# Wider variance matmuls, one more step of lag in the convolution pipeline, reordered vector and fold products, and re-tuned PE warm-up matmuls

A Trainium2 kernel in raw Bass, reviewed for correctness before it was run.

## The reference

~~~python
import numpy as np
import jax
import jax.numpy as jnp
def _softmax(x, axis=-1):
    return jax.nn.softmax(x, axis=axis)
def _gelu(x):
    return jax.nn.gelu(x, approximate=True)
def _silu(x):
    return jax.nn.silu(x)
def _sigmoid(x):
    return jax.nn.sigmoid(x)
def _layernorm(x, axis=-1, eps=1e-05):
    m = jnp.mean(x, axis=axis, keepdims=True)
    v = jnp.var(x, axis=axis, keepdims=True)
    return (x - m) / jnp.sqrt(v + eps)
def _scatter_add(tgt, idx, src, axis=0):
    return tgt.at[idx].add(src)
def _segment_sum(src, seg, n):
    return jax.ops.segment_sum(src, seg, n)
kernel_name = 'mk_conv_attn_hybrid_d2_conv_nchw256_r2_5ba38e'
def setup_inputs(seed: int=0):
    np.random.seed(seed)
    _w = jnp.asarray
    def _rec_inputs():
        import jax
        import jax.numpy as jnp
        _gk = jax.random.key(seed)
        x = -0.0005207 + 1.001 * jax.random.normal(jax.random.fold_in(_gk, 1), (2, 128, 32, 32), jnp.float32)
        return x
    x = _rec_inputs()
    def _L0_conv_setup():
        import jax, jax.numpy as jnp
        import numpy as np
        KS = 7
        P = 3
        EPS = 1e-05
        def _unfold(xp, H, W, ks):
            i = jnp.arange(H)[:, None, None, None] + jnp.arange(ks)[None, None, :, None]
            j = jnp.arange(W)[None, :, None, None] + jnp.arange(ks)[None, None, None, :]
            return xp[:, :, i, j]
        key = jax.random.key(seed)
        ks = jax.random.split(key, 9)
        B, Cin, Cout, H, W = (2, 128, 128, 32, 32)
        s = 1.0 / np.sqrt(Cin)
        return {'x': jax.random.normal(ks[0], (B, Cin, H, W), dtype=jnp.float32), 'wq': jax.random.normal(ks[1], (Cout, Cin), dtype=jnp.float32) * s, 'bq': jax.random.normal(ks[2], (Cout,), dtype=jnp.float32) * 0.01, 'wk': jax.random.normal(ks[3], (Cout, Cin), dtype=jnp.float32) * s, 'bk': jax.random.normal(ks[4], (Cout,), dtype=jnp.float32) * 0.01, 'wv': jax.random.normal(ks[5], (Cout, Cin), dtype=jnp.float32) * s, 'bv': jax.random.normal(ks[6], (Cout,), dtype=jnp.float32) * 0.01, 'gamma': jnp.ones((Cout,), dtype=jnp.float32), 'beta': jnp.zeros((Cout,), dtype=jnp.float32)}
    _L0_conv_all = _L0_conv_setup()
    _L0_conv_in = {k: v for k, v in _L0_conv_all.items() if k in ('wq', 'bq', 'wk', 'bk', 'wv', 'bv', 'gamma', 'beta')}
    del _L0_conv_all
    def _L1_attn_setup():
        import jax, jax.numpy as jnp
        import numpy as np
        B, N, D, H = (4, 512, 128, 8)
        key = jax.random.key(seed)
        k1, k2, k3 = jax.random.split(key, 3)
        x = jax.random.normal(k1, (B, N, D), dtype=jnp.float32)
        Wqkv = jax.random.normal(k2, (D, 3 * D * H), dtype=jnp.float32) * 0.02
        bqkv = jnp.zeros((3 * D * H,), dtype=jnp.float32)
        W0 = jax.random.normal(k3, (D * H, D), dtype=jnp.float32) * 0.02
        b0 = jnp.zeros((D,), dtype=jnp.float32)
        return {'x': x, 'Wqkv': Wqkv, 'bqkv': bqkv, 'W0': W0, 'b0': b0}
    _L1_attn_all = _L1_attn_setup()
    _L1_attn_in = {k: v for k, v in _L1_attn_all.items() if k in ('Wqkv', 'bqkv', 'W0', 'b0')}
    del _L1_attn_all
    def _L1_ffn_setup():
        import math
        import jax, jax.numpy as jnp
        import numpy as np
        CAPACITY_FACTOR = 1.25
        TOP_K = 2
        LN_EPS = 1e-05
        def _layer_norm(x, gamma, beta):
            mu = jnp.mean(x, axis=-1, keepdims=True)
            var = jnp.var(x, axis=-1, keepdims=True)
            return (x - mu) * jax.lax.rsqrt(var + LN_EPS) * gamma + beta
        key = jax.random.key(seed)
        ks = jax.random.split(key, 4)
        B, S, D, F, E = (8, 2048, 128, 256, 8)
        x = jax.random.normal(ks[0], (B, S, D), dtype=jnp.float32)
        Wr = jax.random.normal(ks[1], (D, E), dtype=jnp.float32) / np.sqrt(D)
        br = jnp.zeros((E,), jnp.float32)
        W1 = jax.random.normal(ks[2], (E, D, F), dtype=jnp.float32) / np.sqrt(D)
        b1 = jnp.zeros((E, F), jnp.float32)
        W2 = jax.random.normal(ks[3], (E, F, D), dtype=jnp.float32) / np.sqrt(F)
        b2 = jnp.zeros((E, D), jnp.float32)
        gamma = jnp.ones((D,), jnp.float32)
        beta = jnp.zeros((D,), jnp.float32)
        return {'x': x, 'Wr': Wr, 'br': br, 'W1': W1, 'b1': b1, 'W2': W2, 'b2': b2, 'gamma': gamma, 'beta': beta}
    _L1_ffn_all = _L1_ffn_setup()
    _L1_ffn_in = {k: v for k, v in _L1_ffn_all.items() if k in ('Wr', 'br', 'W1', 'b1', 'W2', 'b2', 'gamma', 'beta')}
    del _L1_ffn_all
    return {'x': x, 'L0_conv_wq': _L0_conv_in['wq'], 'L0_conv_bq': _L0_conv_in['bq'], 'L0_conv_wk': _L0_conv_in['wk'], 'L0_conv_bk': _L0_conv_in['bk'], 'L0_conv_wv': _L0_conv_in['wv'], 'L0_conv_bv': _L0_conv_in['bv'], 'L0_conv_gamma': _L0_conv_in['gamma'], 'L0_conv_beta': _L0_conv_in['beta'], 'L1_attn_Wqkv': _L1_attn_in['Wqkv'], 'L1_attn_bqkv': _L1_attn_in['bqkv'], 'L1_attn_W0': _L1_attn_in['W0'], 'L1_attn_b0': _L1_attn_in['b0'], 'L1_ffn_Wr': _L1_ffn_in['Wr'], 'L1_ffn_br': _L1_ffn_in['br'], 'L1_ffn_W1': _L1_ffn_in['W1'], 'L1_ffn_b1': _L1_ffn_in['b1'], 'L1_ffn_W2': _L1_ffn_in['W2'], 'L1_ffn_b2': _L1_ffn_in['b2'], 'L1_ffn_gamma': _L1_ffn_in['gamma'], 'L1_ffn_beta': _L1_ffn_in['beta']}
def reference(x, L0_conv_wq, L0_conv_bq, L0_conv_wk, L0_conv_bk, L0_conv_wv, L0_conv_bv, L0_conv_gamma, L0_conv_beta, L1_attn_Wqkv, L1_attn_bqkv, L1_attn_W0, L1_attn_b0, L1_ffn_Wr, L1_ffn_br, L1_ffn_W1, L1_ffn_b1, L1_ffn_W2, L1_ffn_b2, L1_ffn_gamma, L1_ffn_beta):
    import jax
    import jax.numpy as jnp
    def _L0_conv_ref(x, wq, bq, wk, bk, wv, bv, gamma, beta):
        import jax, jax.numpy as jnp
        import numpy as np
        KS = 7
        P = 3
        EPS = 1e-05
        def _unfold(xp, H, W, ks):
            i = jnp.arange(H)[:, None, None, None] + jnp.arange(ks)[None, None, :, None]
            j = jnp.arange(W)[None, :, None, None] + jnp.arange(ks)[None, None, None, :]
            return xp[:, :, i, j]
        B, Cin, H, W = x.shape
        C = wq.shape[0]
        k2 = KS * KS
        q = jnp.einsum('bchw,oc->bohw', x, wq) + bq[None, :, None, None]
        k = jnp.einsum('bchw,oc->bohw', x, wk) + bk[None, :, None, None]
        v = jnp.einsum('bchw,oc->bohw', x, wv) + bv[None, :, None, None]
        pad = ((0, 0), (0, 0), (P, P), (P, P))
        kp = jnp.pad(k, pad)
        vp = jnp.pad(v, pad)
        ku = _unfold(kp, H, W, KS).reshape(B, C, k2, H, W)
        vu = _unfold(vp, H, W, KS).reshape(B, C, k2, H, W)
        frac = jnp.einsum('bchw,bcphw->bhwp', q, ku)
        frac = jnp.where(frac != 0, frac, -jnp.inf)
        attn = jax.nn.softmax(frac, axis=-1)
        out = jnp.einsum('bhwp,bcphw->bchw', attn, vu)
        mean = out.mean(axis=(0, 2, 3), keepdims=True)
        var = out.var(axis=(0, 2, 3), keepdims=True)
        out = (out - mean) * jax.lax.rsqrt(var + EPS)
        out = out * gamma[None, :, None, None] + beta[None, :, None, None]
        return jax.nn.relu(out)
    def _L1_attn_ref(x, Wqkv, bqkv, W0, b0):
        import jax, jax.numpy as jnp
        import numpy as np
        B, N, D, H = (4, 512, 128, 8)
        b, n, d = x.shape
        h = Wqkv.shape[1] // (3 * d)
        qkv = x @ Wqkv + bqkv
        q, k, v = jnp.reshape(qkv, (3, b, n, d, h))
        score = jnp.einsum('bnqh,btqh->bnth', q, k) * d ** (-0.5)
        attn = jax.nn.softmax(score, axis=1)
        av = jnp.einsum('bnnh,bnqh->bnqh', attn, v)
        out = av.reshape(b, n, d * h) @ W0 + b0
        return out
    def _L1_ffn_ref(x, Wr, br, W1, b1, W2, b2, gamma, beta):
        import math
        import jax, jax.numpy as jnp
        import numpy as np
        CAPACITY_FACTOR = 1.25
        TOP_K = 2
        LN_EPS = 1e-05
        def _layer_norm(x, gamma, beta):
            mu = jnp.mean(x, axis=-1, keepdims=True)
            var = jnp.var(x, axis=-1, keepdims=True)
            return (x - mu) * jax.lax.rsqrt(var + LN_EPS) * gamma + beta
        B, S, D = x.shape
        E = Wr.shape[1]
        N = B * S
        K = TOP_K
        logits = jnp.mean(x, axis=1) @ Wr + br
        routing_weights = jax.nn.softmax(logits, axis=-1)
        capacity = float(math.ceil(N * CAPACITY_FACTOR / E))
        expected_loads = routing_weights.sum(axis=0) * (N / B)
        scale = jnp.where(expected_loads > capacity, capacity / expected_loads, 1.0)
        routing_weights = jax.nn.softmax(routing_weights * scale, axis=-1)
        rw_tok = jnp.broadcast_to(routing_weights[:, None, :], (B, S, E)).reshape(N, E)
        top_w, top_i = jax.lax.top_k(rw_tok, K)
        top_w = jax.nn.softmax(top_w, axis=-1)
        xf = x.reshape(N, D)
        h = jax.nn.gelu(jnp.einsum('nd,edf->enf', xf, W1) + b1[:, None, :], approximate=False)
        y = jnp.einsum('enf,efd->end', h, W2) + b2[:, None, :]
        w_dense = jnp.zeros((N, E), x.dtype).at[jnp.arange(N)[:, None], top_i].add(top_w)
        out = jnp.einsum('ne,end->nd', w_dense, y).reshape(B, S, D)
        out = _layer_norm(out + x, gamma, beta)
        return out
    def _gn(v, G=32, eps=1e-05):
        B_, C_, H_, W_ = v.shape
        g = v.reshape(B_, G, C_ // G, H_, W_)
        m = jnp.mean(g, axis=(2, 3, 4), keepdims=True)
        s = jnp.var(g, axis=(2, 3, 4), keepdims=True)
        return ((g - m) / jnp.sqrt(s + eps)).reshape(v.shape)
    def _ln_c(v, eps=1e-06):
        m = jnp.mean(v, axis=1, keepdims=True)
        s = jnp.var(v, axis=1, keepdims=True)
        return (v - m) / jnp.sqrt(s + eps)
    def _ln_t(v, eps=1e-05):
        m = jnp.mean(v, axis=-1, keepdims=True)
        s = jnp.var(v, axis=-1, keepdims=True)
        return (v - m) / jnp.sqrt(s + eps)
    def _to_tokens(v):
        B_, C_, H_, W_ = v.shape
        return v.reshape(B_, C_, H_ * W_).transpose(0, 2, 1)
    def _from_tokens(t, like):
        B_, C_, H_, W_ = like.shape
        return t.transpose(0, 2, 1).reshape(B_, C_, H_, W_)
    x = x + _L0_conv_ref(_gn(x), L0_conv_wq, L0_conv_bq, L0_conv_wk, L0_conv_bk, L0_conv_wv, L0_conv_bv, L0_conv_gamma, L0_conv_beta)
    t = _to_tokens(x)
    t = t + _L1_attn_ref(_ln_t(t), L1_attn_Wqkv, L1_attn_bqkv, L1_attn_W0, L1_attn_b0)
    t = t + _L1_ffn_ref(_ln_t(t), L1_ffn_Wr, L1_ffn_br, L1_ffn_W1, L1_ffn_b1, L1_ffn_W2, L1_ffn_b2, L1_ffn_gamma, L1_ffn_beta)
    x = _from_tokens(t, x)
    return x
_drawn_inputs = setup_inputs
def setup_inputs(seed=0):
    import zlib
    import numpy as np
    out = dict(_drawn_inputs(seed))
    spreads = {'L0_conv_gamma': (1.0, 0.2),
     'L0_conv_beta': (0.0, 0.1),
     'L1_attn_bqkv': (0.0, 2.0),
     'L1_attn_b0': (0.0, 0.269),
     'L1_ffn_br': (0.0, 0.8),
     'L1_ffn_b1': (0.0, 0.397),
     'L1_ffn_b2': (0.0, 0.27),
     'L1_ffn_gamma': (1.0, 0.2),
     'L1_ffn_beta': (0.0, 0.447)}
    factors = {'L0_conv_bq': 3.374,
     'L0_conv_bk': 200.0,
     'L0_conv_bv': 200.0,
     'L1_attn_Wqkv': 64.0,
     'L1_attn_W0': 64.0}
    for name, (base, spread) in spreads.items():
        noise = np.random.default_rng([zlib.crc32(name.encode()), seed]).standard_normal(out[name].shape)
        drawn = base * np.exp(spread * noise) if base else spread * noise
        out[name] = jnp.asarray(drawn.astype(out[name].dtype))
    for name, factor in factors.items():
        out[name] = (out[name] * factor).astype(out[name].dtype)
    return out
~~~

## The kernel before

This version passed the check below.

Parts that the change does not touch are left out, as marked.

~~~python
from contextlib import ExitStack
import concourse.bass as bass
from concourse import mybir
F32 = mybir.dt.float32
BF16 = mybir.dt.bfloat16
F32R = mybir.dt.float32r
U32 = mybir.dt.uint32
ALU = mybir.AluOpType
ACT = mybir.ActivationFunctionType
AX_X = mybir.AxisListType.X
P = 128
NEG = -1.0e30
BIG = 3.0e38
BAND_KEYS = 362
def build(nc, t):
    x_in, out = t["x"], t["out"]
    a_store = nc.dram_tensor("a_store", [t["L1_attn_W0"].shape[0] // P * 8, P], mybir.dt.float32, kind="Internal").ap()
    B, C, H, W = x_in.shape
    HW = H * W
    N = B * HW
    assert C == P and W == 32 and B == 2
    GN_SIZE = C // 32
    BAND = BAND_KEYS
    KEYS = 3 * P
    BLOCKS = HW // P
    RUN = 16
    LINES = HW // RUN
    SHEARED = HW + RUN * RUN
    BUFS = 4
    D = C
    HEADS = t["L1_attn_Wqkv"].shape[1] // (3 * D)
    GROUP_AT = [0]
    for r in range(3):
        GROUP_AT.append(GROUP_AT[-1] + (HW - r + 2) // 3)
    SCORE_SCALE = float(D) ** -0.5
    TILES = HW // P
    PER_IMAGE = TILES
    E = t["L1_ffn_Wr"].shape[1]
    FF = t["L1_ffn_W1"].shape[2]
    FC = FF // P
    TOPK = 2
    CAPACITY = float(-(-N * 1.25 // E))
# ... lines 43 to 55 left out
    with ctx:
        def sb(name, shape, dt=F32):
            return ctx.enter_context(nc.sbuf_tensor(name, shape, dt))
        def sem(name):
            return ctx.enter_context(nc.semaphore(name))
        ps = ctx.enter_context(nc.psum_tensor("ps", [P, 8 * 512], F32))
# ... lines 62 to 77 left out
        NVEC = 8
        NROWS = NVEC + E * FC + E
        NCOLS = NROWS + 3 * HEADS
        cols = sb("cols", [P, NCOLS])
        VEC = {n: cols[:, i:i + 1] for i, n in enumerate(
# ... lines 83 to 96 left out
        with ExitStack() as conv_only:
            conv_k_hi, conv_k_lo = (
                conv_only.enter_context(nc.sbuf_tensor(n, [P, 2, HW], F32R)) for n in ("conv_k_hi", "conv_k_lo"))
# ... lines 100 to 102 left out
        with ExitStack() as image_0_first:
            xs_first = image_0_first.enter_context(nc.sbuf_tensor("xs_first", [P, 4, HW], F32))
# ... lines 105 to 108 left out
        ROWS = N // P
# ... lines 110 to 116 left out
        with ExitStack() as early:
            probs = early.enter_context(nc.sbuf_tensor("probs", [P, BUFS, KEYS], F32))
            probsT = early.enter_context(nc.sbuf_tensor("probsT", [P, BUFS, KEYS], F32))
            conv_q_hi = early.enter_context(nc.sbuf_tensor("conv_q_hi", [P, N], F32R))
            conv_q_lo = early.enter_context(nc.sbuf_tensor("conv_q_lo", [P, N], F32R))
        with ExitStack() as middle:
            kT_hi, kT_lo, qT_hi, qT_lo = (
                middle.enter_context(nc.sbuf_tensor(n, [P, 2, HW], F32R)) for n in ("kT_hi", "kT_lo", "qT_hi", "qT_lo"))
        with ExitStack() as values_phase:
            t1, _, xs = (values_phase.enter_context(nc.sbuf_tensor(n, shape, F32)) for n, shape in (
# ... lines 127 to 136 left out
        with ExitStack() as key_input:
            xk = key_input.enter_context(nc.sbuf_tensor("xk", [P, 2, HW], F32))
        fold = sb("fold", [P, HEADS, 3, D])
        with ExitStack() as conv_mask:
            band = conv_mask.enter_context(nc.sbuf_tensor("band_sb", [P, PER_IMAGE, BAND], BF16))
            wvT = conv_mask.enter_context(nc.sbuf_tensor("wvT", [P, HEADS, 3, C], F32))
        with ExitStack() as image_0_second:
            xs_second = image_0_second.enter_context(nc.sbuf_tensor("xs_second", [P, 4, HW], F32))
# ... lines 145 to 162 left out
        FOLD_BANKS = 3 * HEADS // 4
        FOLD_AT = (6, 7, 1, 2, 6, 7)
        VB_BANK = 0
# ... lines 166 to 203 left out
        LN = [ln_sems(k) for k in range(3)]
# ... lines 205 to 210 left out
        xs_image_0 = sem("xs_image_0")
        ab_ps, xs_sb, xs_used = (sem(n) for n in ("ab_ps", "xs_sb", "xs_used"))
        t1_ready, t1_beta = sem("t1_ready"), sem("t1_beta")
        mb_ready, lg_ps, r_in, r_exp = (sem(n) for n in ("mb_ready", "logits_ps", "r_in", "r_exp"))
        idx_ready, w1_ready, w2_ready = sem("idx_ready"), sem("w1_ready"), sem("w2_ready")
        h_ps, h_full, h_sb, h_lo, y_ps = (sem(n) for n in ("h_ps", "h_full", "h_sb", "h_lo", "y_ps"))
        b2_ps, b2_centred, w2_mean_ready, w2_centred = (sem(n) for n in (
            "b2_ps", "b2_centred", "w2_mean_ready", "w2_centred"))
        xn_hi_ready, xn_lo_ready = sem("xn_hi_ready"), sem("xn_lo_ready")
        last_diagonal = sem("last_diagonal")
        out_ready = [sem(f"out_ready{c}") for c in range(4)]
        LN_PARTS = [((0, 1), (2, 3)), ((0, 1), (2, 3)), ((0, 1), (2,), (3,))]
        ident_of_tiles = ident[:, :].rearrange("p (i n) -> p i n", i=1).broadcast_to([P, 4, P])
        def rstd_of(c):
            return rstd[:, 4 * c:4 * c + 4].rearrange("p (i n) -> p i n", n=1).broadcast_to([P, 4, P])
        CONV_TILES = N // P
        LAG_T, LAG_V = 2, 3
        CONV_STEPS = CONV_TILES + LAG_V
        CHUNKS = HW // 512
        def score_bank(n):
            return n % 3
        def out_bank(n):
            return 3 + n % 3
        def conv_at(step, lag):
            return step - lag if 0 <= step - lag < CONV_TILES else None
        def of_chunk(c):
            return c // CHUNKS, c % CHUNKS * 512
        def shift_at(b, j):
            return bank((j - 1) % 3, 0, 1) if b == 0 else bank(4, j, j + 1)
        FIRST_JOBS = (("k", 0), ("q", 0), ("k", 1))
        STEP_JOB = {0: ("v", 0), 1: ("q", 1), 2: ("v", 1), 4: ("k", 2), 5: ("q", 2), 6: ("k", 3), 7: ("v", 2),
                    9: ("q", 3), 10: ("v", 3)}
        STEP_OF = {job: s for s, job in STEP_JOB.items()}
        JOB_BANK = dict(zip(FIRST_JOBS, (6, 7, 5))) | {job: 6 + n % 2 for n, job in enumerate(STEP_JOB.values())}
        PREVIOUS_IN_BANK = dict(zip(STEP_JOB.values(), FIRST_JOBS[:2] + tuple(STEP_JOB.values())))
# ... lines 246 to 249 left out
        THIRDS = ((0, 22, 0), (22, 43, 2), (43, 64, 1))
        def xs_of_image_0(h):
            return (xs_first, xs_second)[h // 4][:, h % 4, :]
        UNITS = 2 * HEADS
        SLOTS = 4
# ... lines 255 to 266 left out
        EXTRA_AT = {"spread": (1, 4), "biases": (2, 4), "turned": (HEADS + 1, 4)}
        JOBS = [("queries", 0, 0), ("keys", 0, 0)] + [job for u in range(UNITS) for job in unit_jobs(u)]
        JOB_AT = {job: g for g, job in enumerate(JOBS)}
        def job_slot(job):
            return JOB_AT[job] % SLOTS
        SUMS_SLOT = (3, 2)
        block = ctx.enter_context(nc.Block())
        @block.sync
        def _(sp):
# ... lines 276 to 280 left out
            sp.dma_start(wvT[:, :, :, :], t["qkv_weights_T"]).then_inc(wvT_in, 16)
            sp.dma_start(w0[:, :, :], t["L1_attn_W0"].rearrange("(d h) c -> d h c", h=HEADS)).then_inc(w0_in, 16)
            sp.dma_start(x[:, :].rearrange("p (b n) -> p b n", b=2), x_in.rearrange("b c h w -> c b (h w)"))\
                .then_inc(x_in_sem, 16)
# ... lines 285 to 304 left out
        def _(pool):
            g = nc.gpsimd
            count = [0]
            def step(inst):
                inst.then_inc(pool_step, 1)
                count[0] += 1
                pool.wait_ge(pool_step, count[0])
            g.memset(norm_eps[:, :], 1e-5).then_inc(norm_consts, 1)
            step(g.memset(ident[:, :], 0.0))
            g.affine_select(out=ident[:, :], in_=ident[:, :], compare_op=ALU.not_equal, fill=1.0, base=0,
                            pattern=[[-1, P]], channel_multiplier=1).then_inc(ident_made, 1)
            pool.wait_ge(ident_made, 1)
            g.tensor_copy(ident_b[:, :], ident[:, :]).then_inc(consts, 1)
            g.memset(ones[:, :], 1.0).then_inc(consts, 1)
            g.memset(mean_w[:, :], 1.0 / C).then_inc(consts, 1)
            gv = group_w[:, :].rearrange("p (g k) -> p g k", k=GN_SIZE)
            step(g.memset(group_w[:, :], 1.0 / GN_SIZE))
# ... lines 322 to 325 left out
            g.tensor_tensor(apart_w[:, :], ident[:, :], group_w[:, :], ALU.subtract).then_inc(consts, 1)
            g.memset(token_w[:, :], 1.0 / HW).then_inc(norm_consts, 1)
            step(g.memset(head_sel[:, :, :], 0.0))
            for part in range(3):
                inst = g.affine_select(out=head_sel[:, :, :], in_=head_sel[:, :, :], compare_op=ALU.not_equal,
                                       fill=1.0, base=-part * HEADS, pattern=[[-1, HEADS], [0, P]],
                                       channel_multiplier=1)
                if part < 2:
                    step(inst)
                else:
                    inst.then_inc(consts, 1)
            g.memset(probs[:, :, BAND:KEYS], 0.0).then_inc(zeroed, 1)
            g.memset(conv_e[:, :, :], 0.0).then_inc(zeroed, 1)
            pool.wait_ge(conv_w_in, 16)
            pool.wait_ge(gn_rstd, 4)
            g.tensor_scalar(conv_ws[:, 1, 1:3, :], conv_wT[:, 1:3, :], st[:, 23:24], 1.0, ALU.mult, ALU.mult)\
                .then_inc(ws_ready[1], 1)
            g.tensor_scalar(conv_ws[:, 1, 0, :], conv_wT[:, 0, :], st[:, 23:24], -1.0, ALU.mult, ALU.mult)\
                .then_inc(ws_ready[1], 1)
            pool.wait_ge(cols_in, 16)
            g.tensor_scalar(bqkv_q[:, :, :], bqkv[:, :, :], SCORE_SCALE, None, ALU.mult).then_inc(bq_ready, 1)
            pool.wait_ge(bn_aff, 1)
            pool.wait_ge(folded, 2)
            for lo, hi, _ in THIRDS:
                third = conv_e[:, 1, lo * RUN:hi * RUN]
                g.tensor_scalar(third, third, st[:, 30:31], st[:, 31:32], ALU.mult, ALU.add).then_inc(bn_scaled, 1)
            pool.wait_ge(vb_sb, 1)
            for part, (src, rest) in enumerate(((vb, vb_rest), (vb_rest, vb), (vb, None))):
                for copy in range(3):
                    g.tensor_copy(vb3[:, :, part, copy, :], src[:, :, :]).then_inc(vb3_ready, 1)
                pool.wait_ge(vb3_ready, 3 * part + 3)
                if rest is not None:
                    step(g.tensor_tensor(rest[:, :, :], src[:, :, :], vb3[:, :, part, 0, :], ALU.subtract))
            def queries_remainder(u):
                pool.wait_ge(q_full, 3 * u + 3)
                g.tensor_tensor(qT_lo[:, u % 2, :], queries_full, qT_hi[:, u % 2, :].bitcast(F32), ALU.subtract)\
                    .then_inc(q_split, 1)
            for u in range(UNITS):
                queries_remainder(u)
                if u == 4:
                    pool.wait_ge(ffn_in, 64)
                    pool.wait_ge(w2_mean_ready, 2)
                    for e in range(E):
                        g.tensor_tensor(w2[:, e, :, :], w2[:, e, :, :],
                                        w2_mean[:, e, :].rearrange("p (f o) -> p f o", o=1).broadcast_to([P, FC, D]),
                                        ALU.subtract).then_inc(w2_centred, 1)
                if u >= HEADS + 3:
                    for h in range(2 * (u - HEADS - 3), min(2 * (u - HEADS - 3) + 2, HEADS)):
                        pool.wait_ge(a_spread[h], 16)
                        pool.wait_ge(xv_ready, 6)
                        g.tensor_tensor(xs_of_image_0(h), xs_of_image_0(h), xv[:, 0, :], ALU.mult)\
                            .then_inc(xs_image_0, 1)
                if u == 2:
                    pool.wait_ge(LN[0]["out"], 4)
                    for image in range(2):
                        for lo, hi, _, tok in groups(2, image):
                            g.tensor_copy(xv[:, image, lo:hi], xn[:, tok:tok + hi - lo]).then_inc(xv_ready, 1)
            for c in range(4):
                pool.wait_ge(xn_hi_ready, c + 1)
                at = slice(c * 512, (c + 1) * 512)
                g.tensor_tensor(xn_lo[:, at], xn[:, at], xn_hi[:, at].bitcast(F32), ALU.subtract)\
                    .then_inc(xn_lo_ready, 1)
            pool.wait_ge(idx_ready, 2)
            pool.wait_ge(xs_used, UNITS)
            for b in range(2):
                for k in range(TOPK):
# ... lines 392 to 394 left out
                    g.tensor_copy(w1_hi[:, b, k, :], chosen).then_inc(w1_ready, 1)
                    pool.wait_ge(w1_ready, 2 * n + 1)
                    g.tensor_tensor(w1_lo[:, b, k, :], chosen, w1_hi[:, b, k, :].bitcast(F32), ALU.subtract)\
                        .then_inc(w1_ready, 1)
            for c in range(3):
                pool.wait_ge(LN[2]["rstd"], 1 if c < 2 else 2)
                g.tensor_tensor(diagonal[:, c, :].rearrange("p (i n) -> p i n", i=4), ident_of_tiles, rstd_of(c),
                                ALU.mult).then_inc(LN[2]["diagonal"], 1)
            for c in range(3):
                pool.wait_ge(LN[2]["out"], c + 1)
                at = slice(c * 512, (c + 1) * 512)
                g.tensor_tensor(conv_o[:, at], centred[:, at], x1[:, at], ALU.add).then_inc(out_ready[c], 1)
        @block.scalar
        def _(act):
# ... lines 409 to 422 left out
            def group_root(b):
                act.wait_ge(gn_var, b + 1)
                a.activation(st[:, 20 + b:21 + b], bank(3 + b, 2, 3), ACT.Sqrt, bias=norm_eps[:, :])\
                    .then_inc(gn_root, 1)
            act.wait_ge(norm_consts, 1)
            group_square(0)
            group_root(0)
            def take_keys(c):
                b, lo = of_chunk(c)
                act.wait_ge(k_ps, c + 1)
                a.activation(conv_k_hi[:, b, lo:lo + 512], bank(JOB_BANK["k", c]), ACT.Identity,
                             bias=conv_b[:, 1, b:b + 1]).then_inc(k_sb, 1)
            def take_queries(c):
                act.wait_ge(q_ps, c + 1)
                a.activation(conv_q_hi[:, c * 512:(c + 1) * 512], bank(JOB_BANK["q", c]), ACT.Identity,
                             bias=conv_b[:, 0, c // 2:c // 2 + 1]).then_inc(q_sb, 1)
            def take_job(kind, c):
                if kind == "k":
# ... lines 441 to 451 left out
            for s in range(CONV_STEPS):
# ... lines 453 to 463 left out
                if n is not None:
# ... lines 465 to 469 left out
                    a.activation(sheared(b, i), bank(out_bank(n), KEYS, 512).rearrange("p (j r) -> p j r", r=RUN),
                                 ACT.Identity, bias=conv_b[:, 2, b:b + 1]).then_inc(cx_sb, 1)
                if s in STEP_JOB:
                    if STEP_JOB[s] == ("k", CHUNKS):
# ... lines 474 to 482 left out
            act.wait_ge(bn_stats, 1)
            a.activation(st[:, 26:27], st[:, 25:26], ACT.Sqrt, bias=norm_eps[:, :]).then_inc(bn_root, 1)
            act.wait_ge(bn_aff, 1)
            act.wait_ge(folded, 2)
            for lo, hi, _ in THIRDS:
                third = conv_e[:, 0, lo * RUN:hi * RUN]
                a.activation(third, third, ACT.Relu, scale=st[:, 30:31], bias=st[:, 31:32]).then_inc(bn_relu, 1)
            for n in range(2, FOLD_BANKS):
                take_folded(n)
            def square(k, c):
                act.wait_ge(LN[k]["centred"], c + 1)
                a.activation(squares[:, c * 512:(c + 1) * 512], centred[:, c * 512:(c + 1) * 512],
                             ACT.Square).then_inc(LN[k]["square"], 1)
            def root(k, n, var_bank):
                act.wait_ge(LN[k]["var"], n + 1)
                tiles = slice(4 * LN_PARTS[k][n][0], 4 * LN_PARTS[k][n][-1] + 4)
                a.activation(rstd[:, tiles], bank(var_bank, 0, 4 * len(LN_PARTS[k][n])), ACT.Sqrt, bias=norm_eps[:, :])\
                    .then_inc(LN[k]["sqrt"], 1)
            square(0, 0)
            square(0, 1)
            root(0, 0, 7)
            square(0, 2)
            square(0, 3)
            root(0, 1, 0)
            load_table(ACT.Exp)
            act.wait_ge(bq_ready, 1)
            def evacuate_keys(u):
                b, h = unit(u)
                act.wait_ge(job_ps, JOB_AT["keys", u, 0] + 1)
                for lo, hi, j, _ in groups(1, b):
                    a.activation(kT_hi[:, u % 2, lo:hi], slot(job_slot(("keys", u, 0)), lo, hi), ACT.Identity,
                                 bias=bqkv[:, j, h:h + 1]).then_inc(k_hi, 1)
            def evacuate_queries(u):
                b, h = unit(u)
# ... lines 517 to 521 left out
                for dst, signal in ((qT_hi[:, u % 2, :], q_hi), (queries_full, q_full)):
                    for lo, hi, j, _ in groups(0, b):
                        a.activation(dst[:, lo:hi], slot(job_slot(("queries", u, 0)), lo, hi), ACT.Identity,
                                     bias=bqkv_q[:, j, h:h + 1], scale=SCORE_SCALE).then_inc(signal, 1)
            def exponential(u, n):
                col = u * TILES + n
# ... lines 528 to 530 left out
                a.activation(exps[:, n % 2, :], slot(job_slot(("score", u, n))), ACT.Exp,
                             bias=nmax_all[:, col:col + 1], accum_out=sum_all[:, col:col + 1]).then_inc(exp_done, 1)
            def weights_exponential(b):
                act.wait_ge(a_sum, b + 1)
# ... lines 535 to 560 left out
            def add_beta(b):
                act.wait_ge(t1_ready, 3 * b + 3)
                at = slice(b * HW, (b + 1) * HW)
                a.activation(x1[:, at], t1[:, at], ACT.Identity, bias=VEC["L1_ffn_beta"]).then_inc(t1_beta, 1)
            def round_tokens(c):
                act.wait_ge(LN[1]["out"], c + 1)
# ... lines 567 to 597 left out
            def gelu(n):
                b, k = n // 4, n % 2
                act.wait_ge(w2_ready, 4 * (b * TOPK + k) + 1)
                for f in range(FC):
# ... lines 602 to 604 left out
                    a.activation(hid[:, n % 2, f, :], bank(2 * (n % 2) + f), ACT.Gelu,
                                 bias=b1s[:, b, k, f:f + 1]).then_inc(h_full, 1)
                    act.wait_ge(h_full, 2 * n + f + 1)
                    if n >= 2:
# ... lines 609 to 621 left out
        def _(pe):
            mm = nc.tensor.matmul
            def keep_warm(n, count):
                for _ in range(count):
                    mm(bank(n), filler[:, 0:P], filler[:, :], start=True, stop=True)
# ... lines 627 to 637 left out
                    .then_inc(gn_apart, 1)
            def group_variance(b):
                pe.wait_ge(gn_square, b + 1)
                mm(bank(3 + b, 2, 3), group_w[:, :], st[:, 16 + b:17 + b], start=False, stop=True)\
                    .then_inc(gn_var, 1)
            def mean_shift(b, j):
                mm(shift_at(b, j), conv_ws[:, b, j, :], st[:, 18 + b:19 + b],
                   start=True, stop=True).then_inc(cb_ps, 1)
            group_apart(0)
            keep_warm(7, 1)
            group_variance(0)
            keep_warm(7, 2)
            pe.wait_ge(conv_w_in, 16)
            def project_job(kind, c):
                to = JOB_BANK[kind, c]
                if kind == "v":
                    b, lo = of_chunk(c)
                    for k in range(4):
                        last = mm(bank(to, k * P, (k + 1) * P), xk[:, b, lo + k * P:lo + (k + 1) * P],
                                  conv_ws[:, b, 2, :], start=True, stop=True)
                    last.then_inc(v_ps, 1)
                elif kind == "k":
                    b, lo = of_chunk(c)
                    mm(bank(to), conv_ws[:, b, 1, :], xk[:, b, lo:lo + 512], start=True, stop=True)\
                        .then_inc(k_ps, 1)
                else:
                    mm(bank(to), conv_ws[:, c // 2, 0, :], xq[:, c * 512:(c + 1) * 512], start=True, stop=True)\
                        .then_inc(q_ps, 1)
            def taken(kind, c):
                pe.wait_ge({"k": k_lo_sb, "q": q_lo_sb, "v": v_sb}[kind], c + 1)
            pe.wait_ge(ws_ready[0], 1)
            mean_shift(0, 1)
            pe.wait_ge(xk_in[0], 16)
            project_job("k", 0)
            pe.wait_ge(ws_ready[0], 2)
            mean_shift(0, 0)
            project_job("q", 0)
            group_apart(1)
            project_job("k", 1)
            group_variance(1)
            pe.wait_ge(ws_ready[0], 3)
            mean_shift(0, 2)
            def step_job(s):
# ... lines 681 to 683 left out
                if STEP_JOB[s] == ("k", CHUNKS):
                    pe.wait_ge(ws_ready[1], 2)
                    pe.wait_ge(xk_in[1], 16)
                    pe.wait_ge(xq_in[1], 16)
# ... lines 688 to 690 left out
            for s in range(CONV_STEPS):
                n = conv_at(s, 0)
                if n is not None:
# ... lines 694 to 699 left out
                        pe.wait_ge(cm_sb, n - 2)
                    q_at = slice(n * P, (n + 1) * P)
                    first, split = i * P, min(BAND, HW - i * P)
                    mm(bank(score_bank(n), 0, BAND), ident_b[:, :], band[:, i, :], start=True, stop=False,
                       skip_group_check=True)
                    for queries, keys in ((conv_q_hi, conv_k_hi), (conv_q_hi, conv_k_lo), (conv_q_lo, conv_k_hi)):
                        for lo, hi, key in ((0, split, first), (split, BAND, 0)):
                            if lo < hi:
                                last = mm(bank(score_bank(n), lo, hi), queries[:, q_at],
                                          keys[:, b, key:key + hi - lo], start=False,
                                          stop=queries is conv_q_lo, skip_group_check=True)
                    last.then_inc(cs_ps, 1)
                n = conv_at(s, LAG_T)
                if n is not None:
                    if n >= 3:
                        pe.wait_ge(cx_sb, n - 2)
                    if n == 0:
                        pe.wait_ge(cb_sb, 3)
                    if n == 1:
                        pe.wait_ge(cb_sb, 6)
                    if n == 2:
                        taken("k", 1)
                    pe.wait_ge(cn_sb, n + 1)
                    for k in range(3):
                        last = nc.tensor.transpose(bank(out_bank(n), k * P, (k + 1) * P),
                                                   probs[:, n % BUFS, k * P:(k + 1) * P], ident[:, :])
                    last.then_inc(ct_ps, 1)
                n = conv_at(s, LAG_V)
                if n is not None:
                    b, i = n // PER_IMAGE, n % PER_IMAGE
                    taken("v", CHUNKS * b + min((i + 2) // 4, CHUNKS - 1))
                    pe.wait_ge(ct_sb, n + 1)
                    for k in range(3):
                        last = mm(bank(out_bank(n), KEYS, 512), vtok[:, b, (i + k) % BLOCKS, :],
                                  probsT[:, n % BUFS, k * P:(k + 1) * P], start=(k == 0), stop=(k == 2))
                    last.then_inc(co_ps, 1)
                step_job(s)
                if s == 0:
                    pe.wait_ge(ws_ready[1], 2)
                    for j in (1, 0, 2):
                        mean_shift(1, j)
            pe.wait_ge(w0_in, 16)
            pe.wait_ge(cols_in, 16)
            pe.wait_ge(cm_sb, CONV_TILES)
            for h in range(HEADS):
                last = mm(bank(VB_BANK, 3 * h, 3 * h + 3), w0[:, h, :], bqkv[:, :, h], start=True, stop=True)
            last.then_inc(vb_ps, 1)
            mm(bank(VB_BANK, 3 * HEADS, 3 * HEADS + E), mean_w[:, :], b2_all, start=True, stop=True).then_inc(b2_ps, 1)
            def fold_products(n):
                if n >= 4:
                    pe.wait_ge(f_m_sb, n - 3)
                for m in range(4 * n, 4 * n + 4):
                    last = mm(bank(FOLD_AT[n], m % 4 * D, (m % 4 + 1) * D), wvT[:, m // 3, m % 3, :], w0[:, m // 3, :],
                              start=True, stop=True)
                last.then_inc(f_m_ps, 1)
            pe.wait_ge(wvT_in, 16)
            for job in (("q", 2 * CHUNKS - 1), ("v", 2 * CHUNKS - 1)):
                taken(*job)
            for n in range(FOLD_BANKS):
                fold_products(n)
            for signal, count, times in ((bn_root, 1, 3), (bn_aff, 1, 3), (bn_relu, 1, 3), (bn_relu, 2, 2)):
                pe.wait_ge(signal, count)
                keep_warm(5, times)
            def channel_means(k, c, source, name, n):
                mm(bank(n), mean_w[:, :], source[:, c * 512:(c + 1) * 512], start=True, stop=True)\
                    .then_inc(LN[k][name], 1)
            def variances(k, part, n, c):
                chunks = LN_PARTS[k][part]
                pe.wait_ge(LN[k]["square"], c + 1)
                for i in range(4 * c, 4 * c + 4):
                    at = i - 4 * chunks[0]
                    last = mm(bank(n, at, at + 1), squares[:, i * P:(i + 1) * P], mean_w[:, 0:1], start=True, stop=True)
                if c == chunks[-1]:
                    last.then_inc(LN[k]["var"], 1)
            def spread(k, c, n):
                mm(bank(n), ones[:, :], diagonal[:, c, :], start=True, stop=True).then_inc(LN[k]["spread"], 1)
            pe.wait_ge(cx_sb, CONV_TILES)
            pe.wait_ge(x1_ready, 3)
            channel_means(0, 0, x1, "mean", 3)
            channel_means(0, 1, x1, "mean", 4)
            pe.wait_ge(x1_ready, 6)
            channel_means(0, 2, x1, "mean", 5)
            pe.wait_ge(f_m_sb, 5)
            channel_means(0, 3, x1, "mean", 6)
# ... lines 784 to 812 left out
            def project(kind, u):
# ... lines 814 to 816 left out
                for at, n, j, tok in segments(section, b):
                    last = mm(slot(job_slot((kind, u, 0)), at, at + n), wqkv[:, h, j, :], xn[:, tok:tok + n],
                              start=True, stop=True)
                last.then_inc(job_ps, 1)
            def scores(u, tile):
                slot_free(JOB_AT["score", u, tile])
# ... lines 823 to 827 left out
                for half in range(2):
# ... lines 829 to 832 left out
                    last = mm(tgt, keys_lo, qT_hi[:, u % 2, at], start=False, stop=True)
                last.then_inc(job_ps, 1)
            def turn(b, n, signal):
                if b:
                    pe.wait_ge(a3_ready, 6)
                tgt = bank(n, rows=9 * HEADS).bitcast(BF16)
                for i in range(TILES):
                    last = nc.tensor.transpose(tgt[:, i * P:(i + 1) * P],
                                               a3[:, b * TILES + i, :, :, :].rearrange("p q a h -> p (q a h)"),
                                               ident_b[:, :])
                last.then_inc(signal, 1)
            def spread_rest(n):
                pe.wait_ge(LN[0]["diagonal"], 4)
                mm(bank(n), ones[:, :], diagonal[:, 2, :], start=True, stop=True)
                mm(bank(n + 1), ones[:, :], diagonal[:, 3, :], start=True, stop=True).then_inc(job_ps, 1)
            def turn_biases(n):
                pe.wait_ge(vb3_ready, 9)
                for j in range(3):
                    last = nc.tensor.transpose(bank(n, rows=9 * HEADS).bitcast(BF16)[:, j * P:(j + 1) * P],
                                               vb3[:, j, :, :, :].rearrange("p q a h -> p (q a h)"), ident_b[:, :])
                last.then_inc(job_ps, 1)
            pe.wait_ge(wqkv_in, 16)
            pe.wait_ge(LN[0]["out"], 1)
# ... lines 856 to 892 left out
            def broadcast(u):
# ... lines 894 to 896 left out
                for half in range(2):
                    last = mm(slot(u % 2, half * 512, (half + 1) * 512), head_sel[:, h, :],
                              aT[:, b, half * 512:(half + 1) * 512], start=True, stop=True)
                last.then_inc(ab_ps, 1)
            def value_products(u):
                b, h = unit(u)
# ... lines 903 to 907 left out
                for at, n, j, _ in segments(2, b):
                    last = mm(slot(SUMS_SLOT[b], at, at + n), fold[:, h, j, :], scaled[:, at:at + n],
                              start=False, stop=False, skip_group_check=True)
                last.then_inc(xs_used, 1)
            pe.wait_ge(aT_sb, 1)
            pe.wait_ge(exp_done, UNITS * TILES - 3)
# ... lines 914 to 929 left out
                if u == 14:
                    pe.wait_ge(LN[1]["centred"], 2)
                    variances(1, 0, 6, 0)
                    variances(1, 0, 6, 1)
            pe.wait_ge(LN[1]["diagonal"], 1)
            spread(1, 0, 6)
            pe.wait_ge(LN[1]["diagonal"], 2)
            spread(1, 1, 7)
            keep_warm(2, 4)
            pe.wait_ge(t1_ready, 6)
            channel_means(1, 2, t1, "mean", 4)
            channel_means(1, 3, t1, "mean", 5)
            variances(1, 1, 0, 2)
            variances(1, 1, 0, 3)
            def logits(c):
                b = c // 2
                pe.wait_ge(mb_ready, c + 1)
                mm(bank(2, b * E, (b + 1) * E), mbb[:, c, :], wr[:, :], start=c % 2 == 0, stop=False)
            def logit_biases(b):
                return mm(bank(2, b * E, (b + 1) * E), ones[0:1, :], br[:, :], start=False, stop=True)
            keep_warm(2, 2)
            pe.wait_ge(ffn_in, 64)
            logits(0)
            logits(1)
            logit_biases(0)
            pe.wait_ge(LN[1]["diagonal"], 3)
            spread(1, 2, 1)
            pe.wait_ge(LN[1]["diagonal"], 4)
            spread(1, 3, 3)
            keep_warm(0, 4)
            logits(2)
            logits(3)
            logit_biases(1).then_inc(lg_ps, 1)
            keep_warm(0, 4)
            for signal, count, times in ((r_exp, 2, 6), (r_in, 2, 4), (r_exp, 4, 4), (idx_ready, 2, 6)):
                pe.wait_ge(signal, count)
                keep_warm(0, times)
            def hidden(n):
                b, half, k = n // 4, n // 2 % 2, n % 2
                pe.wait_ge(w1_ready, 2 * (b * TOPK + k) + 2)
                pe.wait_ge(xn_lo_ready, n // 2 + 1)
                if n >= 2:
# ... lines 972 to 979 left out
            def outputs(n):
# ... lines 981 to 985 left out
                for f in range(FC):
# ... lines 987 to 991 left out
                    last = mm(tgt, w2_lo[:, b, k, f, :], hid_hi[:, n % 2, f, :], start=False,
                              stop=(k == 1 and f == FC - 1))
                last.then_inc(y_ps, 1)
            hidden(0)
            hidden(1)
            keep_warm(7, 2)
            for n in range(8):
                outputs(n)
                if n + 2 < 8:
                    hidden(n + 2)
                if n in (4, 6):
                    variances(2, 0, 6, n // 2 - 2)
            variances(2, 1, 7, 2)
            keep_warm(3, 3)
            variances(2, 2, 0, 3)
            for c in range(3):
                pe.wait_ge(LN[2]["diagonal"], c + 1)
                spread(2, c, 1 + c)
            pe.wait_ge(last_diagonal, 1)
            spread(2, 3, 4)
        @block.vector
        def _(dve):
            v = nc.vector
            count = [0]
            def step(inst):
                inst.then_inc(dve_step, 1)
                count[0] += 1
# ... lines 1019 to 1028 left out
            def image_rstd(b):
                dve.wait_ge(gn_var, b + 1)
                v.tensor_copy(st[:, 18 + b:19 + b], bank(5 - 2 * b, 0, 1)).then_inc(gn_rstd, 1)
                dve.wait_ge(gn_root, b + 1)
                v.reciprocal(st[:, 22 + b:23 + b], st[:, 20 + b:21 + b]).then_inc(gn_rstd, 1)
            def shift_bias(b, j):
# ... lines 1035 to 1046 left out
            for j, sign in ((1, 1.0), (0, -1.0), (2, 1.0)):
                v.tensor_scalar(conv_ws[:, 0, j, :], conv_wT[:, j, :], st[:, 22:23], sign, ALU.mult, ALU.mult)\
                    .then_inc(ws_ready[0], 1)
            dve.wait_ge(cols_in, 16)
            shift_bias(0, 1)
# ... lines 1052 to 1071 left out
            stats = [0]
            def channel_stats(b, lo, hi, tiles):
                dve.wait_ge(cx_sb, tiles)
                v.bn_stats(bn6[:, stats[0], :], conv_e[:, b, lo:hi]).then_inc(dve_step, 1)
                stats[0] += 1
# ... lines 1077 to 1133 left out
            v.scalar_tensor_tensor(st[:, 31:32], st[:, 30:31], st[:, 27:28], VEC["L0_conv_beta"], ALU.mult, ALU.add)\
                .then_inc(bn_aff, 1)
            dve.wait_ge(vb_ps, 1)
            v.tensor_copy(vb[:, :, :], bank(VB_BANK, 0, 3 * HEADS).rearrange("p (h j) -> p j h", j=3)).then_inc(vb_sb, 1)
            dve.wait_ge(b2_ps, 1)
            v.tensor_tensor(b2c[:, :], b2_all, bank(VB_BANK, 3 * HEADS, 3 * HEADS + E), ALU.subtract)\
                .then_inc(b2_centred, 1)
# ... lines 1141 to 1157 left out
            def reciprocals(k, n):
                dve.wait_ge(LN[k]["sqrt"], n + 1)
                tiles = slice(4 * LN_PARTS[k][n][0], 4 * LN_PARTS[k][n][-1] + 4)
                v.reciprocal(rstd[:, tiles], rstd[:, tiles]).then_inc(LN[k]["rstd"], 1)
            def lay_diagonal(k, c, signal):
                part = [c in chunks for chunks in LN_PARTS[k]].index(True)
# ... lines 1164 to 1391 left out
_INS = ["x", "L0_conv_wq", "L0_conv_bq", "L0_conv_wk", "L0_conv_bk", "L0_conv_wv", "L0_conv_bv",
# ... lines 1393 to 1395 left out
def kernel(**inputs):
# ... lines 1397 to 1402 left out
    for name in _INS:
        a = np.ascontiguousarray(inputs[name])
        arrays[f"in_{name}"] = a
        tensors[name] = nc.dram_tensor(f"in_{name}", a.shape, mybir.dt.from_np(a.dtype), kind="ExternalInput").ap()
    tensors["out"] = nc.dram_tensor("out_0", inputs["x"].shape, F32, kind="ExternalOutput").ap()
# ... lines 1408 to 1437 left out
    for name, a in layouts.items():
        arrays[f"laid_{name}"] = np.ascontiguousarray(a)
        tensors[name] = nc.dram_tensor(f"laid_{name}", a.shape, mybir.dt.from_np(a.dtype), kind="ExternalInput").ap()
# ... lines 1441 to 1444 left out
~~~

## The change

The change aims to keep the PE clock warm and take PE stalls off the critical path. The layer-norm variance matmuls become 64 columns wide, and ScalarE reads one column of each group. The convolution pipeline transposes and applies values one step later. The small bias products are interleaved with the weight-fold products, filler matmuls are added around known waits, and the large Pool memset moves behind the first scaled weights.

~~~diff
--- before.py
+++ after.py
@@ -219,13 +219,14 @@
         xn_hi_ready, xn_lo_ready = sem("xn_hi_ready"), sem("xn_lo_ready")
         last_diagonal = sem("last_diagonal")
         out_ready = [sem(f"out_ready{c}") for c in range(4)]
         LN_PARTS = [((0, 1), (2, 3)), ((0, 1), (2, 3)), ((0, 1), (2,), (3,))]
+        WIDE = 64
         ident_of_tiles = ident[:, :].rearrange("p (i n) -> p i n", i=1).broadcast_to([P, 4, P])
         def rstd_of(c):
             return rstd[:, 4 * c:4 * c + 4].rearrange("p (i n) -> p i n", n=1).broadcast_to([P, 4, P])
         CONV_TILES = N // P
-        LAG_T, LAG_V = 2, 3
+        LAG_T, LAG_V = 3, 4
         CONV_STEPS = CONV_TILES + LAG_V
         CHUNKS = HW // 512
         def score_bank(n):
             return n % 3
@@ -334,8 +335,9 @@
                     step(inst)
                 else:
                     inst.then_inc(consts, 1)
             g.memset(probs[:, :, BAND:KEYS], 0.0).then_inc(zeroed, 1)
+            pool.wait_ge(ws_ready[0], 3)
             g.memset(conv_e[:, :, :], 0.0).then_inc(zeroed, 1)
             pool.wait_ge(conv_w_in, 16)
             pool.wait_ge(gn_rstd, 4)
             g.tensor_scalar(conv_ws[:, 1, 1:3, :], conv_wT[:, 1:3, :], st[:, 23:24], 1.0, ALU.mult, ALU.mult)\
@@ -495,9 +497,10 @@
                              ACT.Square).then_inc(LN[k]["square"], 1)
             def root(k, n, var_bank):
                 act.wait_ge(LN[k]["var"], n + 1)
                 tiles = slice(4 * LN_PARTS[k][n][0], 4 * LN_PARTS[k][n][-1] + 4)
-                a.activation(rstd[:, tiles], bank(var_bank, 0, 4 * len(LN_PARTS[k][n])), ACT.Sqrt, bias=norm_eps[:, :])\
+                a.activation(rstd[:, tiles], bank(var_bank, 0, 4 * len(LN_PARTS[k][n]) * WIDE)[:, ::WIDE],
+                             ACT.Sqrt, bias=norm_eps[:, :])\
                     .then_inc(LN[k]["sqrt"], 1)
             square(0, 0)
             square(0, 1)
             root(0, 0, 7)
@@ -646,8 +649,10 @@
             group_apart(0)
             keep_warm(7, 1)
             group_variance(0)
             keep_warm(7, 2)
+            pe.wait_ge(gn_root, 1)
+            keep_warm(7, 3)
             pe.wait_ge(conv_w_in, 16)
             def project_job(kind, c):
                 to = JOB_BANK[kind, c]
                 if kind == "v":
@@ -708,8 +713,11 @@
                                 last = mm(bank(score_bank(n), lo, hi), queries[:, q_at],
                                           keys[:, b, key:key + hi - lo], start=False,
                                           stop=queries is conv_q_lo, skip_group_check=True)
                     last.then_inc(cs_ps, 1)
+                if s == CONV_TILES:
+                    for job in (("q", 2 * CHUNKS - 1), ("v", 2 * CHUNKS - 1)):
+                        taken(*job)
                 n = conv_at(s, LAG_T)
                 if n is not None:
                     if n >= 3:
                         pe.wait_ge(cx_sb, n - 2)
@@ -727,8 +735,10 @@
                 n = conv_at(s, LAG_V)
                 if n is not None:
                     b, i = n // PER_IMAGE, n % PER_IMAGE
                     taken("v", CHUNKS * b + min((i + 2) // 4, CHUNKS - 1))
+                    if s > CONV_TILES:
+                        keep_warm(7, 2)
                     pe.wait_ge(ct_sb, n + 1)
                     for k in range(3):
                         last = mm(bank(out_bank(n), KEYS, 512), vtok[:, b, (i + k) % BLOCKS, :],
                                   probsT[:, n % BUFS, k * P:(k + 1) * P], start=(k == 0), stop=(k == 2))
@@ -740,24 +750,25 @@
                         mean_shift(1, j)
             pe.wait_ge(w0_in, 16)
             pe.wait_ge(cols_in, 16)
             pe.wait_ge(cm_sb, CONV_TILES)
-            for h in range(HEADS):
-                last = mm(bank(VB_BANK, 3 * h, 3 * h + 3), w0[:, h, :], bqkv[:, :, h], start=True, stop=True)
-            last.then_inc(vb_ps, 1)
-            mm(bank(VB_BANK, 3 * HEADS, 3 * HEADS + E), mean_w[:, :], b2_all, start=True, stop=True).then_inc(b2_ps, 1)
+            def vector_products(h):
+                return mm(bank(VB_BANK, 3 * h, 3 * h + 3), w0[:, h, :], bqkv[:, :, h], start=True, stop=True)
             def fold_products(n):
                 if n >= 4:
                     pe.wait_ge(f_m_sb, n - 3)
                 for m in range(4 * n, 4 * n + 4):
                     last = mm(bank(FOLD_AT[n], m % 4 * D, (m % 4 + 1) * D), wvT[:, m // 3, m % 3, :], w0[:, m // 3, :],
                               start=True, stop=True)
                 last.then_inc(f_m_ps, 1)
             pe.wait_ge(wvT_in, 16)
-            for job in (("q", 2 * CHUNKS - 1), ("v", 2 * CHUNKS - 1)):
-                taken(*job)
             for n in range(FOLD_BANKS):
                 fold_products(n)
+                if n < 4:
+                    vector_products(2 * n)
+                    last = vector_products(2 * n + 1)
+            last.then_inc(vb_ps, 1)
+            mm(bank(VB_BANK, 3 * HEADS, 3 * HEADS + E), mean_w[:, :], b2_all, start=True, stop=True).then_inc(b2_ps, 1)
             for signal, count, times in ((bn_root, 1, 3), (bn_aff, 1, 3), (bn_relu, 1, 3), (bn_relu, 2, 2)):
                 pe.wait_ge(signal, count)
                 keep_warm(5, times)
             def channel_means(k, c, source, name, n):
@@ -766,10 +777,11 @@
             def variances(k, part, n, c):
                 chunks = LN_PARTS[k][part]
                 pe.wait_ge(LN[k]["square"], c + 1)
                 for i in range(4 * c, 4 * c + 4):
-                    at = i - 4 * chunks[0]
-                    last = mm(bank(n, at, at + 1), squares[:, i * P:(i + 1) * P], mean_w[:, 0:1], start=True, stop=True)
+                    at = (i - 4 * chunks[0]) * WIDE
+                    last = mm(bank(n, at, at + WIDE), squares[:, i * P:(i + 1) * P], mean_w[:, 0:WIDE],
+                              start=True, stop=True)
                 if c == chunks[-1]:
                     last.then_inc(LN[k]["var"], 1)
             def spread(k, c, n):
                 mm(bank(n), ones[:, :], diagonal[:, c, :], start=True, stop=True).then_inc(LN[k]["spread"], 1)
@@ -938,26 +950,27 @@
             keep_warm(2, 4)
             pe.wait_ge(t1_ready, 6)
             channel_means(1, 2, t1, "mean", 4)
             channel_means(1, 3, t1, "mean", 5)
+            keep_warm(2, 5)
             variances(1, 1, 0, 2)
             variances(1, 1, 0, 3)
             def logits(c):
                 b = c // 2
                 pe.wait_ge(mb_ready, c + 1)
                 mm(bank(2, b * E, (b + 1) * E), mbb[:, c, :], wr[:, :], start=c % 2 == 0, stop=False)
             def logit_biases(b):
                 return mm(bank(2, b * E, (b + 1) * E), ones[0:1, :], br[:, :], start=False, stop=True)
-            keep_warm(2, 2)
+            keep_warm(2, 3)
             pe.wait_ge(ffn_in, 64)
             logits(0)
             logits(1)
             logit_biases(0)
             pe.wait_ge(LN[1]["diagonal"], 3)
             spread(1, 2, 1)
             pe.wait_ge(LN[1]["diagonal"], 4)
             spread(1, 3, 3)
-            keep_warm(0, 4)
+            keep_warm(0, 6)
             logits(2)
             logits(3)
             logit_biases(1).then_inc(lg_ps, 1)
             keep_warm(0, 4)
@@ -1001,10 +1014,11 @@
                     hidden(n + 2)
                 if n in (4, 6):
                     variances(2, 0, 6, n // 2 - 2)
             variances(2, 1, 7, 2)
+            keep_warm(3, 4)
+            variances(2, 2, 0, 3)
             keep_warm(3, 3)
-            variances(2, 2, 0, 3)
             for c in range(3):
                 pe.wait_ge(LN[2]["diagonal"], c + 1)
                 spread(2, c, 1 + c)
             pe.wait_ge(last_diagonal, 1)
~~~

## The check

The check is the build for the chip, then a run in the instruction-level simulator with its race detector on. The run must end, and the outputs must be finite and agree with the reference within bounds. The ways it can end:

A. it passes
B. a data race: two accesses to the same memory (SBUF, PSUM or DRAM) that nothing orders, a PSUM bank conflict among them
C. a semaphore race: a wait that different increments can meet, or an increment or clear that is not ordered with a wait and can change what the wait sees
D. deadlock or hang: instructions wait on each other for ever, whether the build finds the cycle, the simulator stops, or the run times out
E. NaN or inf turns up in an output or on the way
F. wrong values: finite, but they differ from the reference by more than the check allows
G. a read of memory that was never written or still holds another tile's data, or an access out of bounds
H. the build refuses the kernel: no space, an operand or instruction that the hardware rules do not allow, or a check of the builder such as low-precision accumulation
I. the chip stops the program with an error

## The review, before the run

**Convolution lag (`LAG_T, LAG_V = 3, 4`), the riskiest edit.** `CONV_STEPS` becomes 20.
- `probs` has 4 slots. `exp(n)` reuses the slot of tile n-4, whose transposes now run at PE step n-1. Score n follows at step n, so `cs_ps` still implies that the slot has been read. A lag of 4 would break this; 3 does not.
- `probsT`: V(n-4) runs at step n and T(n) at step n+3. The copy that follows `ct_ps` n+1 therefore comes after the last reader.
- Out banks: T(n) waits `cx_sb` ≥ n-2, which frees bank 3+n%3. V(n-3) is issued at step n+1, two steps before T(n) at step n+3, as before.
- `cb_sb` 3, `cb_sb` 6 and `taken("k", 1)` are tied to the tile number and move with T to a later step. Value chunks are needed later too, so `STEP_JOB` has more slack.
- The remaining doubt is the unseen DVE and ACT loops. A literal step there that waits for `cx_sb` of tile s-3 at DVE step s would hang: ACT reaches that evacuation only at step s+1, behind an exponential that needs DVE's next maximum. Visible code uses `conv_at` and the named lags.

**New bank 7 fillers in the loop.** They run at s = 17, 18 and 19. The last job in bank 7 is q3 and the last in bank 6 is v3. The new `if s == CONV_TILES` block waits `q_lo_sb` 4 and `v_sb` 4 first. Score 12 and V(10) already needed these, so the block adds no cycle and also covers the fold products in banks 6 and 7.

**Vector and fold products.** `fold_products` has its own local `last`, so the outer `last` is `vector_products(7)`. All eight heads are issued in n = 0..3, and `vb_ps` is incremented once.
- `b2_ps` now comes after folds 4 and 5, which need `f_m_sb` 1 and 2. The loop `range(2, FOLD_BANKS)` on ACT indicates that folds 0 and 1 are taken before the BN wait, so DVE's later wait on `b2_ps` closes no loop.
- DVE's copy of bank 0 columns 0:24 is not ordered against the b2 matmul on columns 24:32. The pair was already unordered in the version that passed, and the columns are disjoint. The gap between the two matmuls is now longer, so a timing-based bank conflict keeps a small chance.

**`WIDE = 64`.** Eight tiles × 64 = 512 columns, exactly one bank. The single-chunk parts use 256.
- `[:, ::WIDE]` gives 8 or 4 values, matching `rstd[:, tiles]`. `mean_w` must have 128 columns, since `channel_means` uses it as the weights for 128 output rows.
- Each group is a single start/stop matmul. By the Trainium skill's PSUM page, a start clears the bank's written bits but not its data, so earlier groups survive.
- Bank 0 in the first norm now covers the b2 columns. DVE read them before producing the `x1_ready` and `centred` values on which PE depends.
- Bank 6 in the second norm waits `centred` 2. Bank 0 there follows `t1_ready` 6. `keep_warm(0, 6)` follows `diagonal` 4, after the root has read bank 0.
- In the last norm, banks 6, 7 and 0 were already overwritten from column 0, so the ordering was already required.

**Other fillers.**
- `pe.wait_ge(gn_root, 1)` needs only `group_variance(0)`, issued earlier. Bank 7 has no reader then.
- Bank 2 fillers precede `logits(0)`.
- Bank 3 fillers follow `outputs(7)`, which consumed the activations from that bank, and precede `spread(2, 2, 3)`.

**Pool.** `pool.wait_ge(ws_ready[0], 3)` matches three DVE increments. The visible producers need `consts` and `norm_consts`, which Pool issues earlier. `ws_ready[1]` arrives later, which costs time only. Writers of `conv_e` should still be gated by `zeroed`.

**Numerics.** Each variance is the same dot product, copied across 64 columns; dtypes do not change.

**Least trusted place:** the unseen DVE convolution loop under the new lag, then the bank 0 sharing between `vb` and b2.

Chances: A 76%, B 7%, C 2%, D 8%, E 1%, F 2%, G 1%, H 2%, I 1%.

Forecast: A

## The result

The version failed with a data race.

~~~text
PsumBankConflict: PSUM bank conflict (core 0): DVE READ(ps) and the earlier PE WRITE(ps) both use PSUM bank 0, partitions 0-31, and nothing orders them: the earlier instruction is PE instruction #270 and engine DVE is only synchronized with PE instructions through #261. Two engines may not access one 2048-byte PSUM bank within the same 32-partition quadrant at the same time, reads included and whether or not their bytes overlap (here partitions 0-127 on PE and 0-127 on DVE): the bank is one single-ported RAM per partition and the hardware does not arbitrate. On trn2 the NEFF runs to completion and NRT reports TRAINIUM_NC_ERROR_TYPE_PSUM_COLLISION (NRT_EXEC_COMPLETED_WITH_ERR, code 1004), a colliding read can return corrupted data and a colliding Activation or DVE write is mostly dropped; measured for every pairing of a PE write, an Activation read or write and a DVE read or write in one block, clean across quadrants and across banks. Order the two with a semaphore wait, or put them on different banks. (neuron-cc's scheduler fences such pairs, in a pass concourse does not run; Tile serializes the accesses to each PSUM bank.)
Prior Instruction I-1640 :  PE Matmult out=[dt.float32@ps_set+24:[[4096, 128], [1, 8]]] in=[dt.float32@cols_set+24:[[56, 128], [1, 8]], dt.float32@mean_w_set:[[128, 128], [1, 128]]] start_tensor_calc=True stop_tensor_calc=True tile_size=(128, 128) tile_position=(0, 0)  update:S[b2_ps]++1
Current Instruction I-3468 : DVE TensorCopy wait:S[vb_ps]>=1 out=[dt.float32@vb_set:[[24, 128], [1, 24]]] in=[dt.float32@ps_set:[[4096, 128], [1, 3], [3, 8]]]  update:S[vb_sb]++1
~~~

## The repair

A later version passed the same check. Against the failing version:

~~~diff
--- before.py
+++ after.py
@@ -757,23 +757,26 @@
                 if n >= 4:
                     pe.wait_ge(f_m_sb, n - 3)
                 for m in range(4 * n, 4 * n + 4):
                     last = mm(bank(FOLD_AT[n], m % 4 * D, (m % 4 + 1) * D), wvT[:, m // 3, m % 3, :], w0[:, m // 3, :],
                               start=True, stop=True)
                 last.then_inc(f_m_ps, 1)
             pe.wait_ge(wvT_in, 16)
             for n in range(FOLD_BANKS):
                 fold_products(n)
+                if n == 0:
+                    mm(bank(VB_BANK, 3 * HEADS, 3 * HEADS + E), mean_w[:, :], b2_all, start=True, stop=True)\
+                        .then_inc(b2_ps, 1)
                 if n < 4:
                     vector_products(2 * n)
                     last = vector_products(2 * n + 1)
-            last.then_inc(vb_ps, 1)
-            mm(bank(VB_BANK, 3 * HEADS, 3 * HEADS + E), mean_w[:, :], b2_all, start=True, stop=True).then_inc(b2_ps, 1)
+                if n == 3:
+                    last.then_inc(vb_ps, 1)
             for signal, count, times in ((bn_root, 1, 3), (bn_aff, 1, 3), (bn_relu, 1, 3), (bn_relu, 2, 2)):
                 pe.wait_ge(signal, count)
                 keep_warm(5, times)
             def channel_means(k, c, source, name, n):
                 mm(bank(n), mean_w[:, :], source[:, c * 512:(c + 1) * 512], start=True, stop=True)\
                     .then_inc(LN[k][name], 1)
             def variances(k, part, n, c):
                 chunks = LN_PARTS[k][part]
                 pe.wait_ge(LN[k]["square"], c + 1)
~~~

## Which parts matter

Each of these was run through the same check:

- only the part of the repair at lines 766 to 766 (from `if n < 4:`) of the failing version: failed with a data race, as before
- only the part of the repair at lines 769 to 770 (from `last.then_inc(vb_ps, 1)`) of the failing version: deadlocked ("DeadlockException: Deadlock detected! / simulate(): machine quiescent with 41 timeline(s) still parked — deadlock: /   core 0 I-150: parked on SemWait { wait: SyncWait { sync_type: semaphore, id: 192, ant_name: Some("q_full"), wait_mode: sem_ge_imm, wait_value: Some(3), wait_reg: None }, receive_overhead_ns: 35 }")

## Why

The fault is the new place of the b2 matmul relative to the increment that releases DVE. In the failing version PE issues folds 0 to 3, each followed by two vector products, and then folds 4 and 5. After the loop come two lines:

`last.then_inc(vb_ps, 1)`
`mm(bank(VB_BANK, 3 * HEADS, 3 * HEADS + E), ...).then_inc(b2_ps, 1)`

`fold_products` has its own local `last`, so the outer `last` is `vector_products(7)`. The increment of `vb_ps` therefore sits on an instruction issued before folds 4 and 5, although the line stands after them.

The tool's numbers fit this. DVE is "only synchronized with PE instructions through #261", which is `vector_products(7)`. Fold 4 is four matmuls, #262 to #265, and fold 5 is #266 to #269. The b2 matmul is then #270, the instruction that the message names.

DVE runs `dve.wait_ge(vb_ps, 1)` and then copies columns 0:24 of bank 0. The b2 matmul writes columns 24:32 of the same bank on all 128 partitions. DVE waits for `b2_ps` only after that copy. The bytes are disjoint, but the rule is per bank and quadrant.

The earlier version had the same direct gap: `vb_ps` on the last vector product, with b2 next. It passed, most likely through an indirect order. There b2 preceded fold 0 in PE's program.

In the failing run #270 lies behind fold 5's wait for `f_m_sb` 2, and it ran before the copy. So two folds had been evacuated by then, by ACT or DVE, since Pool cannot read PSUM. If ACT took them, its loop `range(2, FOLD_BANKS)` puts them before `bn_root`, on which DVE's batch-norm work presumably waits. Either way DVE stood behind fold 0, and so behind b2. Moving b2 after fold 5 removed that cover. The evacuation lines and DVE's wait are left out, so this step is inferred.

The repair issues b2 once, after fold 0 and before `vector_products(0)`. PE's matmuls complete in program order, so `vb_ps` on `vector_products(7)` now covers b2. This is a true order, not a silenced check.

Two things matter together: the early b2 matmul and the removal of the late one. The runs of parts decide it.
- With only the early matmul added, the late one still stood after `vector_products(7)`, and the race remained.
- With only the tail replaced, no b2 matmul was left and nothing incremented `b2_ps`. DVE's `dve.wait_ge(b2_ps, 1)` comes first in code order, and its later layer-norm work then never starts. ACT's query evacuation follows the first layer norm, so it is held up. Pool stays parked at `pool.wait_ge(q_full, 3 * u + 3)` with u = 0, the one parked wait printed. The link from DVE's wait to Pool's is read from the code.

Writing the increment under `if n == 3` changes nothing by itself, because `last` is the same instruction in both spellings.

The longer lag, `WIDE`, the fillers and Pool's new wait are untouched by the repair, which passed.

## On a chip

It could do harm on a chip: the Trainium skill's PSUM page says that a TensorE write and a VectorE read in one bank and quadrant at the same time raise an error even at disjoint columns, and that a colliding read mostly returns wrong data. Whether the two would overlap in time here is not shown; the run shows only that nothing orders them.

## The review in hindsight

The review named the right pair but chose A and gave B 7%. The step that failed reads: "The pair was already unordered in the version that passed, and the columns are disjoint." It looked only at the direct semaphore, `vb_ps`, and took the earlier pass as a sign that the gap was mostly tolerated.

Disjoint columns close nothing, because the PSUM page guards by bank and quadrant. A checker that follows ordering also gives reason to ask what had ordered the pair before.

The material was in the bullet just before: folds 0 and 1 "are taken before the BN wait". In the earlier version b2 preceded fold 0, so any chain from a fold's evacuation to DVE also covered b2. In the new version b2 follows fold 5, and no fold taken before the batch norm can cover it.

The review also noted that the outer `last` is `vector_products(7)` and that the gap to b2 was now longer, but it treated this as a matter of timing and did not ask what still ordered b2, now the ninth matmul after that increment. Listing bank 0 second among the least trusted places was right. The lines that evacuate folds 0 and 1 are left out, so the old indirect order could be inferred but not read.

## What to carry to other kernels

When compute instructions on one engine are reordered, list for each moved one the increments on it or on a compute instruction or drain after it in program order, and check that each access to the same bank by another engine that should follow it still waits, directly or through a chain, for one of them; check also that it still waits for the accesses that should come before it. A passing version may owe its order to an indirect chain through other work, so a direct wait that was already missing calls for a fresh proof of order after the move. For PSUM, judge by bank and quadrant, not by columns. `last.then_inc` marks the instruction that `last` names, not the place where the line stands.
